# A change to a kernel

A Trainium2 kernel in raw Bass. Each change is traced through the code before it is run; then its result is given, and at the end why.

## The inputs

From the reference program:

~~~python
kernel_name = 'mk_gps_d1_gnn_r32_a1e355'
~~~

The reference program's inputs, by name, type and shape:

~~~text
x: float32 [3125, 256]
src: int32 [50000]
dst: int32 [50000]
edge_weight: float32 [50000]
L0_gnn_W: float32 [512, 256]
L0_gnn_b: float32 [256]
L0_mix_w_qkv: float32 [768, 256, 5]
L0_mix_bn_gamma: float32 [768]
L0_mix_bn_beta: float32 [768]
L0_mix_w_dw: float32 [768, 1, 5]
L0_mix_w_pw: float32 [768, 32, 1]
L0_mix_w_res: float32 [256, 512, 1]
L0_mix_b_res: float32 [256]
L0_ffn_Wr: float32 [256, 8]
L0_ffn_br: float32 [8]
L0_ffn_ln_g: float32 [8, 256]
L0_ffn_ln_b: float32 [8, 256]
L0_ffn_W1: float32 [8, 256, 1024]
L0_ffn_b1: float32 [8, 1024]
L0_ffn_W2: float32 [8, 1024, 256]
L0_ffn_b2: float32 [8, 256]
~~~

## The kernel

This version passes the check below. Parts that the changes do not touch are left out, as marked.

~~~python
from contextlib import ExitStack
import numpy as np
import concourse.bass as bass
from concourse import mybir
ALU = mybir.AluOpType
ACT = mybir.ActivationFunctionType
AX = mybir.AxisListType.X
F32 = mybir.dt.float32
BF16 = mybir.dt.bfloat16
F16 = mybir.dt.float16
I32 = mybir.dt.int32
I16 = mybir.dt.int16
ds = bass.ds
N, C, E = 3125, 256, 50000
T = 125
NT = N // T
EC = E // T
KC = 20
NK = EC // KC
GE = 32
NQ = GE
NF = 4
CODE = 0x1000
ROW = 0xFFF
TOP = 0x3000
LOW = 0x3FFF
EG = 8
BG = 128 // GE
KG = (KC * T + 2 * NT * (GE - 1)) // GE
assert NK * KC == EC and KG <= 128
GM = (EC * T + NT * (GE - 1)) // GE
EB = -(-GM // BG)
SB = -(-GM // EG)
EU = SB + NT - 1
EN = 2 * EU
UP = 228
RS = 8
RL = 3
BQ = 100
assert SB <= 2 * BQ and EU <= UP and UP % 12 == 0
SPARE = 2 * BQ * EG
MID = float(KG * GE // 2)
Q3 = 768
OC = Q3 // 128
NG = 16
TC = 500
NE, H = 8, 1024
TB = (2 * N + NE * 127) // 128
ZG = NE + 2
ZW = C + ZG
LA = [0, 3, 6, 9, 12, 13]
LN_ = 3
WIDE = 6
ROUND = 12582912.0
CEIL = 127.0 / 128 - 0.5 + 1.0 / 256
FLOOR = -0.5 + 1.0 / 256
SR = 8
YB = 5
AHEAD = 10
EARLY = 3
G0 = OC * 7
G1 = G0 + 9
GT = 16
GH = 6
SEG = NT + 3
def up(n):
    return (n - 1.0) / n - 0.5 + 0.5 / n
def down(n):
    return -0.5 + 0.5 / n
LN_EPS = 1e-5
MAXNORM = float(np.float32(1.0 - 1e-5))
REACH = float(np.arctanh(np.float64(MAXNORM)))
MIN_NORM = 1e-15
ATT_EPS = 1e-15
GR = 2 * RS
def need(eng, sem, count):
    if isinstance(count, int) and count <= 0:
        return
    eng.wait_ge(sem, count)
def over(eng, count, ring, body, ahead=0, peel=1):
    last = (count - ahead) // ring
    for t in range(min(peel * ring, count)):
        body(t, t % ring, t // ring)
    if last > peel:
        with eng.Fori(peel, last) as i:
            for s in range(ring):
                body(i * ring + s, s, i)
    for t in range(max(peel, last) * ring, count):
        body(t, t % ring, t // ring)
def tiles_to(k):
    return AHEAD + min((NT - AHEAD) * k // (NK - 1), NT - AHEAD)
def third(t):
    return (t + 1) // 3
def mark(seg):
    return G1 + (EU - GT - G1) * seg // SEG
def build(nc, io):
    with ExitStack() as ctx:
        def sb(name, shape, dt=F32):
            return ctx.enter_context(nc.sbuf_tensor(name, shape, dt))
        def sem(name):
            return ctx.enter_context(nc.semaphore(name))
        A = sb("arena_a", [128, OC * N])
        CC = sb("arena_c", [128, NT * C + 2 * N + GR * C])
        D = sb("arena_d", [128, 4 * H])
        ED = sb("arena_e", [128, 4 * H])
        X = sb("x", [128, NT, C])
# ... lines 107 to 110 left out
        small = sb("small", [128, 1500])
        bn = sb("bn", [128, 50 * OC])
        def cutter(area):
            at = [0]
            def cut(n, dt=F32):
                a = area[:, at[0]:at[0] + n]
                at[0] += n
                return a if dt == F32 else a.bitcast(dt)
            return cut
        HC = A[:, :].rearrange("p (j n) -> p j n", j=OC)
        W1 = A[:, 0:NE * 2 * H].rearrange("p (e k h) -> p e k h", e=NE, k=2)
        b2s = A[:, NE * 2 * H:NE * 2 * H + NE * C].rearrange("p (e c) -> p e c", e=NE)
        ACC = CC[0:T, 2 * N:2 * N + NT * C].rearrange("p (t c) -> p t c", t=NT)
        S = CC[:, 0:2 * N]
        HT = S.rearrange("p (k n) -> p k n", k=2)
        R = CC[:, NT * C + 2 * N:]
        ring = R.rearrange("p (g c) -> p g c", g=GR)
        W2 = CC[:, 0:NE * 8 * C].rearrange("p (e k c) -> p e k c", e=NE, k=8)
        cut = cutter(small)
        iota, ident, ones = [cut(128) for _ in range(3)]
        pcol = cut(1)
# ... lines 132 to 146 left out
        prod = A[0:T, 0:NT * EC // 2].bitcast(F16).rearrange("p (t c k) -> p t c k", t=NT, c=KC)
        cut = cutter(A[:, NT * EC // 2:])
        same = cut((KC - 1) * EC // 2, BF16)[0:T, :].rearrange("p (s n) -> p s n", s=KC - 1)
        tile_c = cut(EC // 2, BF16)[0:T, :]
        pc = cut(EC)[0:T, :]
        e_q = cut(EC // 2, BF16)[0:T, :]
        member = A[0:T, NT * EC:NT * EC + NT * EC // 2].bitcast(BF16).rearrange("p (t c k) -> p t c k", t=NT, c=KC)
        cut = cutter(A)
        hotq = [cut(NQ * KC // 2, BF16)[0:T, :].rearrange("p (a q c) -> p a q c", q=NQ, c=2) for _ in range(2)]
        hotf = [cut(NF * NQ * KC // 2, BF16)[0:T, :].rearrange("p (a n c) -> p a n c", n=NF * NQ, c=2) for _ in range(2)]
        cut = cutter(A[:, 15000:])
        src_i, dst_i = [cut(EC, I32)[0:T, :] for _ in range(2)]
        w_e, src_f, tile_f, e1 = [cut(EC)[0:T, :] for _ in range(4)]
        w_bits = w_e.bitcast(I32)
        zero = S[:, 3750:3750 + SPARE // BQ * GE * NF // 2]
        cut = cutter(A[:, 15000:])
        hotp = [cut(64 * KC, BF16)[0:T, :].rearrange("p (a n c) -> p a n c", n=128, c=4) for _ in range(2)]
        hb = [cut(C)[0:T, :] for _ in range(2)]
        ybuf = [cut(C)[0:T, :] for _ in range(2)] + [R[0:T, 2700 + C * s:2700 + C * s + C] for s in range(YB - 2)]
        cut = cutter(ED)
        field = cut(NF * EC // 2, BF16)[0:T, :].rearrange("p (f c) -> p f c", f=NF)
        iota_c = cut(128 * 4 // 2, BF16)[0:T, :].rearrange("p (n c) -> p n c", c=4)
        staged = cut(NK * GE * NF // 2)
        ebase = staged[0:T, 0:NT * NK // 2].bitcast(F16)
        stage = staged.bitcast(BF16).rearrange("p (k n) -> p k n", k=NK)
        didx = cut(NK, I32)
        keep_on = cut((NK - 1) * NT // 2 + 1, BF16)[:, 0:(NK - 1) * NT].rearrange("p (k t) -> p k t", t=NT)
        carry = [cut(GE * NF // 2, BF16)[0:NT, :] for _ in range(2)]
        gfirst_t = cut(NK)[0:NT, :]
        cut = cutter(ED[:, 3700:])
        trow, srow, nrow = [cut(n, I32) for n in (UP // 4, UP // 3, UP // 3)]
        cut = cutter(A[:, 11500:])
        iota_u, ubase, usb = [cut(UP) for _ in range(3)]
        ustep, ufrac, uneed = [cut(UP // 2, BF16)[0:NT, :] for _ in range(3)]
        usel = cut(UP, BF16).rearrange("p (q u) -> p q u", q=2)
        udiag = cut(3 * NT)[0:NT, :].rearrange("p (k t) -> p k t", k=3)
        ucol = cut(3)[0:NT, :]
        utile, uneed_f, upack = [cut(UP)[0:1, :] for _ in range(3)]
        place_hot = A[0:NT, 10000:10000 + NK * 64].bitcast(BF16).rearrange("p (k n) -> p k n", k=NK)
        cut = cutter(ED)
        recs_raw = cut(4 * 128 * NF // 2, BF16)[0:BQ, :].rearrange("p (q e f) -> p q e f", q=2, f=NF)
        wcols = cut(2 * UP)
        gix = cut(4 * BQ, I32)
        rowb = cut(UP, BF16)
        cut = cutter(ED)
        code = [cut(2 * UP, I32) for _ in range(2)]
        code += [a[:, 0:2 * UP].bitcast(I32) for a in (ED[:, 2108:2656], ED[:, 2656:3656])]
        cut = cutter(ED)
        hot = [cut(T * 4, BF16).rearrange("p (n c) -> p n c", c=8) for _ in range(2)]
        cut = cutter(ED[:, 2656:])
        sel = [cut(T) for _ in range(SR)]
        cut = cutter(R)
        cut(2 * EC)
        gcmp = cut(NK * NT).rearrange("p (k t) -> p k t", k=NK)
        in_tile, in_chunk = [cut(NT * NK) for _ in range(2)]
        assert 2 * EC + 3 * NK * NT <= 2700
        cut = cutter(R[:, GR * C - 256:])
        ident_b, tri_b, ones_b = [cut(64, BF16) for _ in range(3)]
        ident_h = cut(64, F16)
        cut = cutter(R)
        pa, pb = [cut(EC)[0:T, :] for _ in range(2)]
        cut = cutter(R)
        bits = [cut(EC, I32)[0:T, :] for _ in range(3)] + [w_bits]
        codes = [field[:, f, :].bitcast(I16) for f in range(NF)]
        e_p = bn[0:T, 40:40 + EC // 2].bitcast(BF16)
        cut = cutter(D)
        ng, gcum, gcum2, gfirst, koff, delta = [cut(NT * NK) for _ in range(6)]
        tot_b = cut(NT * NK // 2, BF16)[0:T, :]
        dest, over_, spare, keep = [cut(NK) for _ in range(4)]
        dumped = cut(NK)
        nblk, bcum = [cut(NT) for _ in range(2)]
        u3 = cut(3 * NT).rearrange("p (k t) -> p k t", k=3)
        ucum = cut(NT)
        cut = cutter(D)
        wq = cut(2 * Q3).rearrange("p (k c) -> p k c", k=2)
        bd = cut(OC * 128).rearrange("p (j c) -> p j c", j=OC)
        wres = cut(4 * C).rearrange("p (k c) -> p k c", k=4)
        bres = cut(C)[0:T, :]
        iota_g = D[:, 4096 - T * 4:4096].bitcast(BF16).rearrange("p (n c) -> p n c", c=8)
        cut = cutter(D)
        oT = [cut(500).rearrange("p (k n) -> p k n", k=4) for _ in range(2)]
        osq = cut(512)[0:T, :]
        cut = cutter(bn)
        dw, gamma, beta, bna, bnb, bnt = [cut(OC) for _ in range(6)]
        bst = cut(42 * OC).rearrange("p (j i k) -> p j i k", j=OC, i=7)
        bmv = cut(2 * OC).rearrange("p (j k) -> p j k", j=OC)
        cut = cutter(S)
        ab = [cut(2 * Q3)[0:T, :] for _ in range(2)]
        den = [cut(512)[0:T, :] for _ in range(2)]
        rden, vr = [cut(512)[0:T, :] for _ in range(2)]
        o = [cut(512)[0:T, :] for _ in range(2)]
        ksum = cut(NG)[0:T, :]
        cut = cutter(D)
        zT = [cut(2 * T).rearrange("p (k n) -> p k n", k=2) for _ in range(2)]
        cut = cutter(D)
        lists = [cut(LN_ * 256, BF16)[0:T, :].rearrange("p (a n c) -> p a n c", a=LN_, c=4) for _ in range(2)]
        owner = [cut(LN_ * 6 * TB, BF16)[0:T, :].rearrange("p (a f b c) -> p a f b c", a=LN_, f=3, c=4) for _ in range(2)]
# ... lines 244 to 246 left out
        emin = cut(NE)[0:T, :]
        cut = cutter(D)
        gel = [cut(H) for _ in range(2)]
        W1b = [a.rearrange("p (k h) -> p k h", k=2) for a in (D[:, 2 * H:4 * H], ED[:, 0:2 * H])]
        xsb = [ED[:, 2880 + ZW * s:2880 + ZW * s + ZW] for s in range(4)]
        cut = cutter(node)
        xeT = [cut(2 * 128).rearrange("p (k n) -> p k n", k=2) for _ in range(2)]
        ysb = [cut(C) for _ in range(2)]
        cut = cutter(ED)
        lg, oh1, oh2, cand, t1, t2 = [cut(200)[0:T, :].rearrange("p (t e) -> p t e", t=NT) for _ in range(6)]
        cs, pos, logit0 = [cut(200)[0:T, :] for _ in range(3)]
        m1, m2, i1, i2, e21, den1 = [cut(NT)[0:T, :] for _ in range(6)]
        sl = cut(2 * NT)[0:T, :].rearrange("p (t c) -> p t c", t=NT)
        bexp, bend, adj8 = [cut(NE)[0:T, :] for _ in range(3)]
        bcmp = cut(TB * NE)[0:1, :].rearrange("p (b e) -> p b e", b=TB)
        brow = cut(TB)[0:1, :]
        slot_b = sl.rearrange("p t c -> p (t c)")
        slot_f = cut(2 * NT)[0:T, :]
        wrap = cut(200)[0:T, :]
        msum_b = cut(100, BF16)[0:T, :]
        assert NE * 2 * H + NE * C <= OC * N
        cut = cutter(bn)
        fetch, home = [cut(TB, I32) for _ in range(2)]
        lcol, ocol = [cut(TB) for _ in range(2)]
        gates = sb("gates", [128, ZG * NT])[0:T, :].rearrange("p (t e) -> p t e", t=NT)
        rz, zbias = gates[:, :, NE], gates[:, :, NE + 1]
        wcol = cut(4)
        pone, ppad = [cut(1) for _ in range(2)]
        expert_row = CC[:, NE * 8 * C:NE * 8 * C + TB].bitcast(I32)
        ps = ctx.enter_context(nc.psum_tensor("ps", [128, 8, 512], F32))
        psf = ps[:, :, :].rearrange("p b n -> p (b n)")
        def unit_sums(u):
            return ps[0:T, 6 + u % 2, 0:C]
        ld_src, ld_edges, ld_w, ld_bd = sem("ld_src"), sem("ld_edges"), sem("ld_w"), sem("ld_bd")
        ld_x = [sem(f"ld_x{u}") for u in range(5)]
        ld_g = sem("ld_g")
        zeroed, bd_zeroed = sem("zeroed"), sem("bd_zeroed")
        filled = sem("filled")
        pool_c = sem("pool_c")
        dve_step, pool_step = sem("dve_step"), sem("pool_step")
        row_in = sem("row_in")
        row_out = sem("row_out")
        act_go = sem("act_go")
        mix_added, m_gb = sem("mixing_added"), sem("m_gb")
        mixed = sem("mixed")
        ft_ready, f2_ready = sem("ft_ready"), sem("f2_ready")
        e_tile, e_mem, e_pairs, e_field = sem("edge_tiles"), sem("edge_members"), sem("edge_pairs"), sem("edge_fields")
        e_part, e_read, e_place = sem("edge_partial_groups"), sem("edge_places_read"), sem("edge_first_places")
        e_left, e_carry = sem("edge_groups_left"), sem("edge_groups_carried")
        e_offs = sem("edge_offsets")
        e_bits = sem("edge_weight_bits")
        e_cnt, e_totb, e_pre = sem("edge_counts"), sem("edge_counts_copied"), sem("edge_prefixes")
        e_groups, e_small = sem("edge_groups"), sem("edge_tile_totals")
        e_prod, e_slot = sem("edge_products"), sem("edge_slots_summed")
        e_dest, e_hot, e_mm, e_stage = sem("edge_dest"), sem("edge_hot"), sem("edge_sort_mm"), sem("edge_staged")
        e_scat, e_tr, e_rec = sem("edge_scattered"), sem("edge_transposed"), sem("edge_records")
        u_steps, u_mm, u_rows = sem("unit_steps"), sem("unit_mm"), sem("unit_rows")
        landed, freed = sem("superblocks_landed"), sem("superblocks_free")
        ln_ready, hb_ready = sem("ln_ready"), sem("hb_ready")
        tp_done, tp_evac = sem("tp_done"), sem("tp_evac")
        y_mm, y_ready, acc_ready, acc_init = sem("y_mm"), sem("y_ready"), sem("acc_ready"), sem("acc_init")
        y_out = [sem(f"y_stored{k}") for k in range(YB)]
        qk_mm, qk_act, qk_dve = sem("qk_mm"), sem("qk_act"), sem("qk_dve")
        bn_ready, hc_ready, bd_ready = sem("bn_ready"), sem("hc_ready"), sem("bd_ready")
        p_h, p_s, a_h, a_s, a_root = sem("mix_h"), sem("mix_s"), sem("mix_h_out"), sem("mix_s_out"), sem("mix_root")
        v_eps, a_den, v_at = sem("mix_eps"), sem("mix_den"), sem("mix_attention")
        p_tr, a_oT, a_sq, p_ft, a_out = sem("mix_tr"), sem("mix_oT"), sem("mix_sq"), sem("mix_ft"), sem("mix_out")
        recs_in = sem("recs_in")
        gix_ready = sem("gix_ready")
        gth = [sem(f"gathered{k}") for k in range(GR)]
        hot_ready, selm, g_mm, g_acc = sem("selection_hot"), sem("selection_ready"), sem("g_mm"), sem("g_acc")
        n_x, n_v, n_p = sem("node_rows"), sem("node_stats"), sem("node_rows_of_pool")
        z_tr, z_T, z_lg = sem("z_tr"), sem("z_T"), sem("z_lg")
# ... lines 320 to 334 left out
        def _(sp):
# ... lines 336 to 352 left out
            for t in range(NT):
                sp.wait_ge(y_ready, t + 1)
                sp.dma_start(y_t[:, t, :], ybuf[t % YB]).then_inc(y_out[t % YB], 16)
                if t == AHEAD + 4:
# ... lines 357 to 361 left out
                    sp.dma_start(beta, io["bn_beta"]).then_inc(ld_w, 16)
                    sp.dma_start(wres, io["w_resT"].rearrange("(k p) c -> p k c", p=128)).then_inc(ld_w, 16)
                    sp.dma_start(bres, io["b_res"].partition_broadcast(T)).then_inc(ld_w, 16)
            sp.wait_ge(e_scat, 16 * NK)
# ... lines 366 to 368 left out
            for a in range(4):
                sp.dma_start(bd[32 * a:32 * a + 32, :, 32 * a:32 * a + 32],
                             io["w_pwT"].rearrange("k (j a c) -> k j a c", j=OC, a=4)[:, :, a, :]).then_inc(ld_bd, 16)
            def load_w2(e):
                sp.dma_start(W2[:, e, :, :], io["W2"][e]).then_inc(w2_in, 16)
            sp.wait_ge(u_rows, 1)
            left = {}
            for s in range(SB):
                d = s - (RS - RL)
                if d >= 0:
# ... lines 379 to 383 left out
                    sp.sem_inc(freed, 1)
                for b in range(2 * s, min(2 * s + 2, EB)):
                    sp.wait_ge(gth[b % GR], 16 * (b // GR + 1))
                sp.sem_inc(landed, 1)
# ... lines 388 to 414 left out
        def _(pool):
            P = nc.gpsimd
            count = [0]
            def chain(ins):
                count[0] += 1
                ins.then_inc(pool_step, 1)
                pool.wait_ge(pool_step, count[0])
# ... lines 422 to 471 left out
            for k in range(YB):
                pool.wait_ge(y_out[k], 16 * len(range(k, NT, YB)))
            pool.wait_ge(gix_ready, 1)
            for b in range(EB):
# ... lines 476 to 480 left out
                pool.indirect_dma_start(ring[:, b % GR, :], None, io["y_d"],
                                        bass.IndirectOffsetOnAxis(gix[:, at:at + 1], 0)).then_inc(gth[b % GR], 16)
            pool.wait_ge(g_acc, EU)
            pool.wait_ge(mixed, 1)
            for t in range(2, NT, 3):
# ... lines 486 to 495 left out
            def fetch_tokens(b):
                need(pool, m_xt, b - 3)
                need(pool, m_wc, b - 3)
                pool.indirect_dma_start(xsb[b % 4], None, io["z_d"],
                                        bass.IndirectOffsetOnAxis(fetch[:, b:b + 1], 0)).then_inc(xs_in[b % 4], 16)
# ... lines 501 to 513 left out
        def _(pe):
# ... lines 515 to 519 left out
            for d in range(1, KC):
                lo = NK * d if d > 1 else 0
                nc.tensor.matmul(ps[0:T, 3, lo:EC], ident_b[0:T, 0:T], same[:, d - 1, lo:EC], start=(d == 1), stop=False)
            pe.wait_ge(e_totb, 1)
# ... lines 524 to 526 left out
            def turn(t):
                pe.wait_ge(hb_ready, t + 1)
                need(pe, tp_evac, t - 1)
                for k in range(2):
                    mm = nc.tensor.transpose(ps[:, 4 - 2 * (t % 2), 128 * k:128 * k + T],
                                             hb[t % 2][:, 128 * k:128 * k + 128], ident[0:T, 0:T])
                mm.then_inc(tp_done, 1)
            def nodes(t):
                pe.wait_ge(tp_evac, t + 1)
                need(pe, y_ready, t - 2)
                need(pe, acc_ready, t - 2)
                for k in range(2):
                    mm = nc.tensor.matmul(ps[0:T, 5 + t % 3, :], HT[:, k, T * t:T * t + T], gnn2[:, k, :], start=(k == 0), stop=(k == 1))
                mm.then_inc(y_mm, 1)
            def tile(t):
                if t + 1 < NT:
                    turn(t + 1)
                nodes(t)
# ... lines 545 to 583 left out
            psb = psf[:, 0:256].bitcast(BF16)
            for q in range(2):
                for j in range(2):
                    at = 128 * (2 * q + j)
                    mm = nc.tensor.transpose(psb[:, at:at + BQ], recs_raw[:, q, 128 * j:128 * j + 128, 0], ident_b[0:BQ, 0:BQ])
            mm.then_inc(e_tr, 1)
            pe.wait_ge(u_rows, 1)
            pe.wait_ge(y_ready, NT)
            pe.wait_ge(acc_ready, NT)
            for f in range(NF):
                for j in range(2):
                    for q in range(2):
                        mm = nc.tensor.matmul(ps[:, (1, 2, 5, 6)[f], UP * j:UP * j + UP], recs_raw[:, q, 128 * j:128 * j + 128, f],
                                              usel[0:BQ, q, :], start=(q == 0), stop=(q == 1))
            mm.then_inc(e_tr, 1)
            pe.wait_ge(e_rec, 3)
            blocks = {}
            def sum_edges(u):
                if u % 3 == 0:
                    packed = pe.value_load(srow[0:1, u // 3:u // 3 + 1], min_val=0, max_val=2 ** 24 - 1)
                    for i in range(3):
                        blocks[u + i] = pe.compute_val((packed >> 8 * i) & 255)
                s = blocks.pop(u)
                at = nc.s_assert_within(pe.compute_val((s & (RS - 1)) * 2), 0, GR - 2,
                                        skip_runtime_bounds_check_because="three bits, doubled")
                pe.wait_ge(landed, pe.compute_val(s + 1))
                pe.wait_ge(selm, 2 * u + 2)
                need(pe, g_acc, u - 1)
                for j in range(2):
                    mm = nc.tensor.matmul(unit_sums(u), sel[(2 * u + j) % SR], ring[:, ds(at + j, 1), :].rearrange("p a c -> p (a c)"),
                                          start=(j == 0), stop=(j == 1))
                mm.then_inc(g_mm, 1)
            pe.wait_ge(ld_w, 16 * 11)
            def project(n):
                i, j = n // OC, n % OC
                w = min(TC, N - i * TC)
                need(pe, qk_act, n - OC + 1)
                for k in range(2):
                    mm = nc.tensor.matmul(ps[:, j, 0:w], wq[:, k, 128 * j:128 * j + 128], HT[:, k, i * TC:i * TC + w],
                                          start=(k == 0), stop=(k == 1))
                mm.then_inc(qk_mm, 1)
            for n in range(7 * OC):
                project(n)
                sum_edges(n)
            for u in range(G0, G1):
                sum_edges(u)
            def channel_rows(t):
                pe.wait_ge(hc_ready, OC)
                pe.wait_ge(qk_act, OC * 7)
                need(pe, a_h, t)
                for j in range(OC):
                    mm = nc.tensor.transpose(psf[0:T, 128 * j:128 * j + 128], HC[:, j, T * t:T * t + T], ident)
                mm.then_inc(p_h, 1)
            def channel_sums(t):
                pe.wait_ge(bd_ready, 1)
                need(pe, a_s, t)
                for j in range(OC):
                    mm = nc.tensor.matmul(psf[0:T, 1024 + 128 * j:1152 + 128 * j], HC[:, j, T * t:T * t + T], bd[:, j, :],
                                          start=True, stop=True)
                mm.then_inc(p_s, 1)
            def mix_transpose(t):
                pe.wait_ge(v_at, 5 * (t + 1))
                need(pe, a_oT, t)
                for k in range(4):
                    mm = nc.tensor.transpose(ps[:, 4, 128 * k:128 * k + T], o[t % 2][:, 128 * k:128 * k + 128], ident[0:T, 0:T])
                mm.then_inc(p_tr, 1)
            def mix_out(t):
                pe.wait_ge(a_oT, t + 1)
                need(pe, a_out, t)
                for k in range(4):
                    mm = nc.tensor.matmul(ps[0:T, 5, 0:C], oT[t % 2][:, k, :], wres[:, k, :],
                                          start=(k == 0), stop=(k == 3))
                mm.then_inc(p_ft, 1)
            for s in range(SEG):
                lo, hi = mark(s), mark(s + 1)
                cut4 = [lo + (hi - lo) * q // 4 for q in range(5)]
                if s < NT:
                    channel_rows(s)
                for b in range(cut4[0], cut4[1]):
                    sum_edges(b)
                if s < NT:
                    channel_sums(s)
                for b in range(cut4[1], cut4[2]):
                    sum_edges(b)
                if 2 <= s < NT + 2:
                    mix_transpose(s - 2)
                for b in range(cut4[2], cut4[3]):
                    sum_edges(b)
                if s >= 3:
                    mix_out(s - 3)
                for b in range(cut4[3], cut4[4]):
                    sum_edges(b)
            for u in range(EU - GT, EU):
                sum_edges(u)
            pe.wait_ge(g_acc, EU)
            def logits(t):
                pe.wait_ge(z_T, t + 1)
                for k in range(2):
                    mm = nc.tensor.matmul(ps[0:T, 7, NE * t:NE * (t + WIDE)], zT[t % 2][:, k, :],
                                          Wr[:, k, :].unsqueeze(1).to_broadcast([128, WIDE, NE]), start=(k == 0), stop=(k == 1))
                mm.then_inc(z_lg, 1)
            def token_transposes(t):
                if t % 3 == 2:
                    pe.wait_ge(n_p, third(t))
                else:
                    pe.wait_ge(n_x, t + 1 - third(t))
                need(pe, z_T, t - 1)
                for k in range(2):
                    mm = nc.tensor.transpose(ps[:, t % 2, 128 * k:128 * k + T], X[0:T, t, 128 * k:128 * k + 128], ident[0:T, 0:T])
                mm.then_inc(z_tr, 1)
# ... lines 694 to 702 left out
            nc.tensor.matmul(ps[0:T, 0, 0:200], late, msum_b, start=True, stop=True).then_inc(prefixed, 1)
            for g in range(len(LA) - 1):
                pe.wait_ge(l_hot, g + 1)
                pe.wait_ge(l_own, g + 1)
                pe.wait_ge(l_tile, g + 1)
                for i in range(4 * LA[g], min(4 * LA[g + 1], 2 * NT)):
                    a = i // 4 - LA[g]
                    mm = nc.tensor.matmul(ps[:, 2, 0:2 * TB], lists[g % 2][:, a, :, i % 4],
# ... lines 711 to 715 left out
            def ex_x(b, s, r):
                need(pe, m_xn, b + 1)
                need(pe, m_xe, 2 * b)
                for k in range(2):
                    mm = nc.tensor.transpose(ps[:, 6, 128 * k:128 * k + 128], xsb[s][:, 128 * k:128 * k + 128], ident)
                mm.then_inc(m_xt, 1)
            def ex_1(b, s):
                need(pe, m_xe, 2 * (b + 1))
                need(pe, m_w1, b + 1)
                need(pe, m_ge, b - 1)
                for j in range(8):
                    for k in range(2):
                        mm = nc.tensor.matmul(psf[:, 1024 * s + 128 * j:1024 * s + 128 * j + 128],
                                              W1b[s][:, k, 128 * j:128 * j + 128], xeT[s][:, k, :],
                                              start=(k == 0), stop=(k == 1))
                mm.then_inc(m_g1, 1)
            def ex_2(b, s, e):
                need(pe, m_ge, b + 1)
                need(pe, m_y, b - 1)
                out = ps[:, 4 + s, 0:C]
                for k in range(8):
                    mm = nc.tensor.matmul(out, gel[s][:, 128 * k:128 * k + 128], W2[:, ds(e, 1), k, :], start=(k == 0), stop=(k == 7))
                mm.then_inc(m_g2, 1)
            def expert_of(b):
                return pe.value_load(expert_row[0:1, ds(b, 1)], min_val=0, max_val=NE - 1)
            ex_x(0, 0, 0)
            def experts(b, s, r):
                ex_1(b, s % 2)
                if not isinstance(b, int) or b + 1 < TB:
                    ex_x(b + 1, (s + 1) % 4, r + (s + 1) // 4)
                if isinstance(b, int) and b == 1:
                    pe.wait_ge(w2_in, 16 * NE)
                if not isinstance(b, int) or b >= 1:
                    ex_2(b - 1, (s + 1) % 2, expert_of(b - 1))
# ... lines 750 to 752 left out
        def _(act):
# ... lines 754 to 763 left out
            def make_h(t):
                need(act, tp_done, t - 1)
                nc.scalar.activation(hb[t % 2], X[0:T, t, :], ACT.Identity, bias=hbias[:, t:t + 1],
                                     scale=scl[:, t:t + 1]).then_inc(hb_ready, 1)
            def turn_out(t):
                if t == 5:
                    act.wait_ge(filled, 16)
                act.wait_ge(tp_done, t + 1)
                nc.scalar.activation(HT[:, :, T * t:T * t + T],
                                     ps[:, 4 - 2 * (t % 2), 0:256].rearrange("p (k n) -> p k n", k=2)[:, :, 0:T],
                                     ACT.Copy).then_inc(tp_evac, 1)
            def nodes_out(t):
                act.wait_ge(y_mm, t + 1)
                need(act, y_out[t % YB], 16 * (t // YB))
                nc.scalar.activation(ybuf[t % YB], ps[0:T, 5 + t % 3, C:2 * C], ACT.Copy, scale=rs1[:, t:t + 1]).then_inc(y_ready, 1)
                nc.scalar.activation(ACC[:, t, :], ps[0:T, 5 + t % 3, 0:C], ACT.Copy, scale=rs1[:, t:t + 1]).then_inc(acc_ready, 1)
            def tile(t):
                if t + 2 < NT:
                    make_h(t + 2)
                if t + 1 < NT:
                    turn_out(t + 1)
                nodes_out(t)
            def stage_out(k):
                act.wait_ge(e_mm, k + 1)
                nc.scalar.activation(stage[:, k, :].rearrange("p (e f) -> p f e", f=NF),
                                     ps[:, k % 2, 0:NF * NQ].rearrange("p (f q) -> p f q", f=NF), ACT.Copy).then_inc(e_stage, 1)
            make_h(0)
            make_h(1)
            turn_out(0)
            for t in range(AHEAD):
                tile(t)
            def carry_out(k):
                act.wait_ge(e_left, k + 1)
                nc.scalar.activation(carry[k % 2].rearrange("p (f e) -> p f e", f=NF),
                                     ps[0:NT, 3, 0:NF * NQ].rearrange("p (e f) -> p f e", f=NF), ACT.Copy).then_inc(e_carry, 1)
            for k in range(NK):
                stage_out(k)
                for t in range(tiles_to(k), tiles_to(k + 1)):
                    tile(t)
                if k + 1 < NK:
                    carry_out(k)
            act.wait_ge(e_scat, 16 * NK)
            act.dma_start(recs_raw.rearrange("p q e f -> p q (e f)")[:, 1, :],
                          io["rec_d"][0:SPARE, :].rearrange("(q p g) n -> p q (g n)", q=2, p=BQ)[:, 1, :]).then_inc(recs_in, 16)
            act.wait_ge(gix_ready, 1)
            act.wait_ge(e_rec, 3)
            def select(b):
                if b >= EN:
                    return
                act.wait_ge(hot_ready, b // 8 + 1)
                need(act, g_mm, (b - SR) // 2 + 1)
                nc.scalar.activation(sel[b % SR], hot[b // 8 % 2][:, :, b % 8], ACT.Copy, scale=wcols[:, b:b + 1]).then_inc(selm, 1)
            def project_out(n):
                i, j = n // OC, n % OC
                w = min(TC, N - i * TC)
                act.wait_ge(qk_mm, n + 1)
                nc.scalar.activation(HC[:, j, i * TC:i * TC + w], ps[:, j, 0:w], ACT.Copy).then_inc(qk_act, 1)
            AH = 6
            for b in range(AH):
                select(b)
            for n in range(7 * OC):
                project_out(n)
                for b in range(2 * n, 2 * n + 2):
                    select(b + AH)
            act.wait_ge(row_in, 4)
            nc.scalar.activation(bnt, bnt, ACT.Sqrt).then_inc(row_out, 1)
            act.wait_ge(bn_ready, 1)
            for j in range(OC):
                nc.scalar.activation(HC[:, j, :], HC[:, j, :], ACT.Relu, bias=bnb[:, j:j + 1],
                                     scale=bna[:, j:j + 1]).then_inc(hc_ready, 1)
                for b in range(2 * G0 + 3 * j, 2 * G0 + 3 * j + 3):
                    select(b + AH)
            def rows_out(t):
                act.wait_ge(p_h, t + 1)
                need(act, v_at, 5 * (t - 1))
                h = psf[0:T, 0:Q3]
                nc.scalar.activation(ab[t % 2][:, 0:Q3], h, ACT.Copy)
                need(act, a_s, t)
                nc.scalar.activation(squares, h, ACT.Square, accum_out=sq_h[:, t:t + 1]).then_inc(a_h, 1)
            def sums_out(t):
                act.wait_ge(p_s, t + 1)
                s2 = psf[0:T, 1024:1024 + Q3]
                v_out = ab[t % 2][:, Q3:].rearrange("p (g c) -> p g c", g=8)
                v_in = s2.rearrange("p (g c) -> p g c", g=8)
                nc.scalar.activation(v_out[:, :, 0:64], v_in[:, :, 0:64], ACT.Relu)
                nc.scalar.activation(v_out[:, :, 64:96], v_in[:, :, 64:96], ACT.Copy)
                act.wait_ge(a_h, t + 1)
                nc.scalar.activation(squares, s2, ACT.Square, accum_out=sq_s[:, t:t + 1]).then_inc(a_s, 1)
                act.wait_ge(a_s, t + 1)
                nc.scalar.activation(root[:, t:t + 1], sq_h[:, t:t + 1], ACT.Sqrt, bias=sq_s[:, t:t + 1]).then_inc(a_root, 1)
            def denominators(t):
                act.wait_ge(v_eps, t + 1)
                nc.scalar.activation(den[t % 2].rearrange("p (g c) -> p g c", g=NG),
                                     ab[t % 2].rearrange("p (g c) -> p g c", g=NG)[:, :, 64:96], ACT.Identity,
                                     bias=epsc[:, t:t + 1]).then_inc(a_den, 1)
            def mix_copy(t):
                act.wait_ge(p_tr, t + 1)
                need(act, p_ft, t - 1)
                nc.scalar.activation(oT[t % 2], ps[:, 4, :].rearrange("p (k n) -> p k n", k=4)[:, :, 0:T], ACT.Copy).then_inc(a_oT, 1)
                need(act, a_sq, t)
                nc.scalar.activation(osq, o[t % 2], ACT.Square, accum_out=o2[:, t:t + 1]).then_inc(a_sq, 1)
            def mix_store(t):
                act.wait_ge(p_ft, t + 1)
                nc.scalar.activation(HC[0:T, 0:4, T * t:T * t + C // 4],
                                     ps[0:T, 5, 0:C].rearrange("p (q c) -> p q c", q=4), ACT.Copy).then_inc(a_out, 1)
            for s in range(SEG):
                lo, hi = mark(s), mark(s + 1)
                cut4 = [lo + (hi - lo) * q // 4 for q in range(5)]
                if 1 <= s < NT + 1:
                    denominators(s - 1)
                for b in range(2 * cut4[0], 2 * cut4[1]):
                    select(b + AH)
                if s < NT:
                    rows_out(s)
                for b in range(2 * cut4[1], 2 * cut4[2]):
                    select(b + AH)
                if s < NT:
                    sums_out(s)
                for b in range(2 * cut4[2], 2 * cut4[3]):
                    select(b + AH)
                if 2 <= s < NT + 2:
                    mix_copy(s - 2)
                for b in range(2 * cut4[3], 2 * cut4[4]):
                    select(b + AH)
                if s >= 3:
                    mix_store(s - 3)
            act.wait_ge(a_sq, NT)
            nc.scalar.activation(tmpa, o2, ACT.Sqrt).then_inc(row_out, 1)
            for t in range(NT):
                if t % 4 == 3:
                    for b in range(2 * (EU - GT + t // 4), 2 * (EU - GT + t // 4) + 2):
                        select(b + AH)
                act.wait_ge(ft_ready, t + 1)
                if t % 8 == 3:
# ... lines 898 to 904 left out
            nc.scalar.activation(tmpb, tmpa, ACT.Tanh).then_inc(row_out, 1)
            for b in range(2 * (EU - GT + GH) + AH, EN):
                select(b)
            for t in range(NT):
                act.wait_ge(z_tr, t + 1)
                need(act, z_lg, t - 1)
                nc.scalar.activation(zT[t % 2], ps[:, t % 2, 0:256].rearrange("p (k n) -> p k n", k=2)[:, :, 0:T], ACT.Copy).then_inc(z_T, 1)
                if t == NT - 2:
                    act.wait_ge(row_in, 6)
# ... lines 914 to 917 left out
            nc.scalar.activation(e21, e21, ACT.Exp).then_inc(row_out, 1)
            for g in range(len(LA) - 1):
                n = LA[g + 1] - LA[g]
                act.wait_ge(l_hot, g + 1)
                nc.scalar.activation(owner[g % 2][:, 0:n, 1, :, :], owner[g % 2][:, 0:n, 0, :, :], ACT.Copy, scale=pone[0:T, :]).then_inc(l_own, 1)
            def gelu(b, s, r):
                need(act, m_g1, b + 1)
                need(act, m_gb, 3 * (b + 1))
                need(act, m_g2, b - 1)
                for j in range(8):
                    ins = nc.scalar.activation(gel[s % 2][:, 128 * j:128 * j + 128],
                                               psf[:, 1024 * (s % 2) + 128 * j:1024 * (s % 2) + 128 * j + 128], ACT.Gelu,
                                               bias=b1c[s % 2][:, j:j + 1])
                ins.then_inc(m_ge, 1)
                if not isinstance(b, int) or b >= 1:
                    y_copy(b - 1, (s + 3) % 4)
            def y_copy(b, s):
                need(act, m_g2, b + 1)
                need(act, m_wc, b + 1)
                need(act, added, 16 * (b - 1))
                nc.scalar.activation(ysb[s % 2], ps[:, 4 + s % 2, 0:C], ACT.Copy, scale=wcol[:, s:s + 1]).then_inc(m_y, 1)
            over(act, TB, 4, gelu)
            y_copy(TB - 1, (TB - 1) % 4)
        @block.vector
        def _(v):
            V = nc.vector
            count = [0]
            def chain(ins):
                count[0] += 1
                ins.then_inc(dve_step, 1)
                v.wait_ge(dve_step, count[0])
# ... lines 949 to 980 left out
            def layer_aggr():
                chain(V.tensor_tensor(tmpa, stats[:, :, 2], stats[:, :, 5], ALU.add))
                V.tensor_tensor(mean_, stats[:, :, 1], stats[:, :, 4], ALU.add)
                chain(V.tensor_tensor(tmpb, stats[:, :, 1], stats[:, :, 4], ALU.subtract))
                chain(V.scalar_tensor_tensor(tmpb, tmpb, 0.25, tmpb, ALU.mult, ALU.mult))
                chain(V.tensor_scalar(mean_, mean_, 0.5, None, ALU.mult))
                chain(V.scalar_tensor_tensor(var_, tmpa, 1.0 / C, tmpb, ALU.mult, ALU.add))
# ... lines 988 to 1004 left out
            chain(V.tensor_scalar(nrm, tmpb, MIN_NORM, None, ALU.max))
            chain(V.tensor_scalar(tmpb, nrm, MAXNORM, None, ALU.min))
            V.tensor_scalar(cc_, tmpb, -1.0, 1.0, ALU.mult, ALU.add)
            chain(V.tensor_scalar(tmpa, tmpb, 1.0, None, ALU.add))
# ... lines 1009 to 1054 left out
            def slots(lo, hi):
                cols = slice(KC * lo, KC * hi)
                chain(V.tensor_scalar(pa.rearrange("p (k c) -> p k c", k=NK)[:, lo:hi, :],
                                      ps[0:T, 3, 0:EC].rearrange("p (c k) -> p k c", c=KC)[:, lo:hi, :], MID, None, ALU.add))
                chain(V.tensor_scalar(pb[:, cols], pa[:, cols], 1.0 / GE, down(GE), ALU.mult, ALU.add))
                chain(V.tensor_scalar(e_p[:, cols], pb[:, cols], ROUND, -ROUND, ALU.add, ALU.add))
                chain(V.scalar_tensor_tensor(e_q[:, cols], e_p[:, cols], -float(GE), pa[:, cols], ALU.mult, ALU.add))
# ... lines 1062 to 1075 left out
            def unit_rows():
                v.wait_ge(u_mm, 1)
                V.tensor_scalar(ubase, ps[:, 3, 0:UP], float(T), None, ALU.mult)
                V.tensor_scalar(utile, ps[0:1, 3, 0:UP], NT - 1.0, None, ALU.min)
                V.tensor_tensor(uneed_f, iota_u[0:1, :], ps[0:1, 4, 0:UP], ALU.add)
                chain(V.tensor_tensor(usb, iota_u, ps[:, 3, UP:2 * UP], ALU.subtract))
                chain(V.tensor_scalar(usb, usb, SB - 1.0, None, ALU.min))
                V.tensor_scalar(usel[:, 0, :], usb, pcol, None, ALU.is_equal)
                V.tensor_scalar(usel[:, 1, :], usb, pcol2, None, ALU.is_equal)
# ... lines 1085 to 1125 left out
            HB = NT // 2
            def bias(lo, hi):
                V.tensor_tensor(ACC[:, lo:hi, :], ACC[:, lo:hi, :], bg[0:T, :].unsqueeze(1).to_broadcast([T, hi - lo, C]),
                                ALU.add).then_inc(acc_init, 1)
# ... lines 1130 to 1139 left out
            def unpack(f):
                raw = ps[:, (1, 2, 5, 6)[f], 0:2 * UP].bitcast(I16).rearrange("p (n h) -> p n h", h=2)[:, :, 1]
                return V.tensor_scalar(code[f], raw, -float(CODE), 0.0, ALU.add, ALU.max)
            for f in (1, 0, 2):
                unpack(f)
# ... lines 1145 to 1154 left out
            def hots(n):
                if 8 * n >= EN:
                    return
                need(v, selm, min(8 * (n - 1), EN))
                V.tensor_tensor(hot[n % 2], rowb[:, 8 * n:8 * n + 8].unsqueeze(1).to_broadcast([128, T, 8]), iota_g,
                                ALU.is_equal).then_inc(hot_ready, 1)
# ... lines 1161 to 1165 left out
            def digits(u):
                if u % 4 or u >= EU:
                    return
                packed = v.value_load(trow[0:1, u // 4:u // 4 + 1], min_val=0, max_val=32 ** 4 - 1)
                for i in range(min(4, EU - u)):
                    rows[u + i] = v.compute_val((packed >> 5 * i) & 31)
            def add_sums(u):
# ... lines 1173 to 1178 left out
                v.wait_ge(g_mm, u + 1)
                need(v, g_acc, u)
                V.tensor_tensor(part, part, unit_sums(u), ALU.add).then_inc(g_acc, 1)
                digits(u + 1)
                if u % 4 == 1:
                    hots(u // 4 + 2)
            def project_stats(n):
                i, j = n // OC, n % OC
                w = min(TC, N - i * TC)
                v.wait_ge(qk_act, n + 1)
                V.bn_stats(bst[:, j, i, :], HC[:, j, i * TC:i * TC + w]).then_inc(qk_dve, 1)
            for n in range(7 * OC):
                if n >= 1:
                    project_stats(n - 1)
                if n == 2 * OC:
                    v.wait_ge(ld_w, 16 * 11)
                    v.wait_ge(ld_bd, 64)
                    for j in range(OC):
                        ins = V.tensor_scalar(bd[:, j, :], bd[:, j, :], dw[:, j:j + 1], None, ALU.mult)
                    ins.then_inc(bd_ready, 1)
                add_sums(n)
            project_stats(7 * OC - 1)
            v.wait_ge(qk_dve, OC * 7)
            for j in range(OC):
                ins = V.bn_aggr(bmv[:, j, :], bst[:, j, :, :].rearrange("p i k -> p (i k)"))
            chain(ins)
# ... lines 1205 to 1209 left out
            V.tensor_tensor(bnb, beta, bnb, ALU.subtract).then_inc(bn_ready, 1)
            for b in range(G0, G1):
                add_sums(b)
            def shrink(t):
                v.wait_ge(a_root, t + 1)
                V.tensor_scalar(epsc[:, t:t + 1], root[:, t:t + 1], ATT_EPS / REACH, ATT_EPS, ALU.mult, ALU.max).then_inc(v_eps, 1)
            def grouped(a):
                return a.rearrange("p (g c) -> p g c", g=NG)
            def key_sums(t):
                v.wait_ge(a_s, t + 1)
                need(v, v_at, 5 * t)
                V.tensor_reduce(ksum, grouped(ab[t % 2])[:, :, 32:64], AX, ALU.add).then_inc(v_at, 1)
            def inverses(t):
                v.wait_ge(a_den, t + 1)
                V.reciprocal(rden, den[t % 2]).then_inc(v_at, 1)
            def values(t):
                v.wait_ge(v_at, 5 * t + 2)
                V.tensor_tensor(grouped(vr), grouped(rden), grouped(ab[t % 2])[:, :, 64:96], ALU.mult).then_inc(v_at, 1)
            def queries(t):
                v.wait_ge(v_at, 5 * t + 3)
                V.tensor_tensor(grouped(rden), grouped(vr), grouped(ab[t % 2])[:, :, 0:32], ALU.mult).then_inc(v_at, 1)
            def products(t):
                v.wait_ge(v_at, 5 * t + 4)
                need(v, p_tr, t - 1)
                need(v, a_sq, t - 1)
                V.tensor_tensor(grouped(o[t % 2]), grouped(rden), ksum.unsqueeze(2).to_broadcast([T, NG, 32]), ALU.mult).then_inc(v_at, 1)
# ... lines 1236 to 1265 left out
            chain(V.reciprocal(tmpa, tmpa))
            chain(V.tensor_scalar(tmpa, tmpa, REACH, 1.0, ALU.mult, ALU.min))
            chain(V.tensor_tensor(cc_, cc_, tmpa, ALU.mult))
            v.wait_ge(a_out, NT)
            bres4 = bres.rearrange("p (q c) -> p q c", q=4)
            for t in range(NT):
# ... lines 1272 to 1281 left out
            chain(V.reciprocal(tmpa, tmpa))
            chain(V.tensor_scalar(tmpb, tmpb, MAXNORM, None, ALU.min))
            chain(V.tensor_tensor(tmpb, tmpb, tmpa, ALU.mult))
            v.wait_ge(ft_ready, NT)
# ... lines 1286 to 1293 left out
            for u in range(done + 1 + GH, EU):
                add_sums(u)
            v.wait_ge(g_acc, EU)
            def row_stats(t):
                if t % 3 == 2:
                    v.wait_ge(n_p, third(t))
                else:
                    v.wait_ge(n_x, t + 1 - third(t))
                V.bn_stats(stats[:, t, :], X[0:T, t, :]).then_inc(n_v, 1)
# ... lines 1303 to 1339 left out
            def best(values, m, idx, hot):
                chain(V.tensor_reduce(m, values, AX, ALU.max))
                chain(V.tensor_tensor(t1, values, m.unsqueeze(2).to_broadcast(lift), ALU.is_equal))
                chain(V.scalar_tensor_tensor(t1, t1, -100.0, eidx, ALU.mult, ALU.add))
                chain(V.tensor_reduce(idx, t1, AX, ALU.min))
                chain(V.tensor_tensor(hot, eneg, idx.unsqueeze(2).to_broadcast(lift), ALU.is_equal))
            best(lg, m1, i1, oh1)
# ... lines 1347 to 1372 left out
            def columns(a, g):
                n = LA[g + 1] - LA[g]
                return a[:, 4 * LA[g]:4 * LA[g + 1]].rearrange("p (a c) -> p a c", c=4).unsqueeze(2), n
            def slot_lists(g):
                need(v, l_mm, g - 1)
                sp_, n = columns(slot_p, g)
                V.tensor_tensor(lists[g % 2][:, 0:n, :, :], sp_.to_broadcast([T, n, 128, 4]),
                                iota_4.unsqueeze(1).to_broadcast([T, n, 128, 4]), ALU.is_equal)
                sq_, n = columns(slot_q, g)
                V.tensor_tensor(owner[g % 2][:, 0:n, 0, :, :], sq_.to_broadcast([T, n, TB, 4]),
                                iota_4[:, 0:TB, :].unsqueeze(1).to_broadcast([T, n, TB, 4]), ALU.is_equal).then_inc(l_hot, 1)
            def slot_tiles(g):
                v.wait_ge(l_hot, g + 1)
                tb_, n = columns(tile_b, g)
                V.tensor_tensor(owner[g % 2][:, 0:n, 2, :, :], owner[g % 2][:, 0:n, 0, :, :], tb_.to_broadcast([T, n, TB, 4]),
                                ALU.mult).then_inc(l_tile, 1)
            def gate_columns():
                v.wait_ge(row_out, 10)
                chain(V.tensor_scalar(den1, e21, 1.0, None, ALU.add))
                chain(V.reciprocal(wgt1, den1))
                V.tensor_tensor(wgt2, wgt1, e21, ALU.mult).then_inc(gate_w, 1)
            def block_experts():
                chain(V.tensor_tensor(bcmp, iota[0:1, 0:TB].unsqueeze(2).to_broadcast([1, TB, NE]),
                                      bend[0:1, :].unsqueeze(1).to_broadcast([1, TB, NE]), ALU.is_ge))
                chain(V.tensor_reduce(brow, bcmp, AX, ALU.add))
                chain(V.tensor_scalar(expert_row[0:1, :], brow, NE - 1.0, None, ALU.min))
                v.sem_inc(tok_slots, 1)
            for g in range(len(LA) - 1):
                slot_lists(g)
                slot_tiles(g)
                if g == 0:
                    gate_columns()
                if g == 2:
                    block_experts()
            v.wait_ge(l_mm, len(LA) - 1)
            chain(V.tensor_copy(ocol, ps[:, 2, 0:TB]))
            chain(V.scalar_tensor_tensor(lcol, ps[:, 2, TB:2 * TB], float(T), ocol, ALU.mult, ALU.add))
# ... lines 1410 to 1432 left out
            def add_bias(b, s):
                e = v.value_load(expert_row[0:1, ds(b, 1)], min_val=0, max_val=NE - 1)
                need(v, m_y, b + 1)
                V.scalar_tensor_tensor(ysb[s % 2], b2s[:, ds(e, 1), :].rearrange("p e c -> p (e c)"), wcol[:, s:s + 1], ysb[s % 2],
                                       ALU.mult, ALU.add).then_inc(m_bias, 1)
            def normalise(s, r):
                v.wait_ge(xs_in[s], 16 * (r + 1))
                V.tensor_scalar(xsb[s][:, 0:C], xsb[s][:, 0:C], xsb[s][:, C + NE:C + NE + 1], xsb[s][:, C + NE + 1:ZW],
                                ALU.mult, ALU.add).then_inc(m_xn, 1)
# ... lines 1442 to 1445 left out
            def expert_v(b, s, r):
                if not isinstance(b, int) or b + 1 < TB:
                    expert_in(b + 1, (s + 1) % 4)
                if not isinstance(b, int) or b + 2 < TB:
                    normalise((s + 2) % 4, r + (s + 2) // 4)
                if isinstance(b, int) and b == 1:
                    v.wait_ge(b_in, 16)
                if not isinstance(b, int) or b >= 1:
                    add_bias(b - 1, (s + 3) % 4)
            over(v, TB, 4, expert_v, ahead=2)
            add_bias(TB - 1, (TB - 1) % 4)
INPUTS = ["x", "src", "dst", "edge_weight", "gnn_W", "gnn_b", "w_qT", "bn_gamma", "bn_beta", "w_dw", "w_pwT",
          "w_resT", "b_res", "Wr", "br", "ln_gT", "ln_bT", "W1", "b1T", "W2", "b2"]
def kernel(x, src, dst, edge_weight, L0_gnn_W, L0_gnn_b, L0_mix_w_qkv, L0_mix_bn_gamma, L0_mix_bn_beta,
# ... lines 1460 to 1463 left out
    def by_chunk(a):
        return np.asarray(a).reshape(OC, 128).T
    values = [x, src, dst, edge_weight, L0_gnn_W, L0_gnn_b, np.asarray(L0_mix_w_qkv)[:, :, 2].T,
              by_chunk(L0_mix_bn_gamma), by_chunk(L0_mix_bn_beta), by_chunk(np.asarray(L0_mix_w_dw)[:, 0, 2]), np.asarray(L0_mix_w_pw)[:, :, 0].T,
# ... lines 1468 to 1472 left out
    for name, value in zip(INPUTS, values):
        a = np.ascontiguousarray(value)
        arrays["in_" + name] = a
        io[name] = nc.dram_tensor("in_" + name, a.shape, mybir.dt.from_np(a.dtype), kind="ExternalInput").ap()
    io["out"] = nc.dram_tensor("out", (N + 128, C), F32, kind="ExternalOutput").ap()
    io["y_d"] = nc.dram_tensor("y_d", (N, C), F32, kind="Internal").ap()
    io["rec_d"] = nc.dram_tensor("rec_d", (SPARE + NK * 128, GE * NF), BF16, kind="Internal").ap()
    io["z_d"] = nc.dram_tensor("z_d", (N, ZW), F32, kind="Internal").ap()
    build(nc, io)
    return run_bass_kernel_spmd(nc, [arrays], core_ids=[0]).results[0]["out"][0:N]
~~~

## The check

Each version is built for the chip and then run in the instruction-level simulator with its race detector on. The run must end, and the outputs must be finite and agree with the reference within bounds. A version can fail by a data race, a semaphore race, a deadlock, NaN or inf, wrong values, a read of memory that it has not written, or a refusal by the build. The simulator fills memory that was never written with NaN and refuses most reads of bytes that still belong to an earlier tile.

## Change 1, to the kernel above

~~~diff
--- before.py
+++ after.py
@@ -54,7 +54,7 @@
 ROUND = 12582912.0
 CEIL = 127.0 / 128 - 0.5 + 1.0 / 256
 FLOOR = -0.5 + 1.0 / 256
-SR = 8
+SR = 12
 YB = 5
 AHEAD = 10
 EARLY = 3
@@ -194,7 +194,10 @@
         cut = cutter(ED)
         hot = [cut(T * 4, BF16).rearrange("p (n c) -> p n c", c=8) for _ in range(2)]
         cut = cutter(ED[:, 2656:])
-        sel = [cut(T) for _ in range(SR)]
+        sel = [cut(T) for _ in range(8)]
+        cut = cutter(ED[:, 2108:2656])
+        sel += [cut(T) for _ in range(4)]
+        assert len(sel) == SR
         cut = cutter(R)
         cut(2 * EC)
         gcmp = cut(NK * NT).rearrange("p (k t) -> p k t", k=NK)
@@ -275,8 +278,9 @@
         expert_row = CC[:, NE * 8 * C:NE * 8 * C + TB].bitcast(I32)
         ps = ctx.enter_context(nc.psum_tensor("ps", [128, 8, 512], F32))
         psf = ps[:, :, :].rearrange("p b n -> p (b n)")
+        mix_sum = ps[0:T, 3, C:2 * C]
         def unit_sums(u):
-            return ps[0:T, 6 + u % 2, 0:C]
+            return ps[0:T, 6 + u % 2 if u < G0 else 5 + (u - G0) % 3, 0:C]
         ld_src, ld_edges, ld_w, ld_bd = sem("ld_src"), sem("ld_edges"), sem("ld_w"), sem("ld_bd")
         ld_x = [sem(f"ld_x{u}") for u in range(5)]
         ld_g = sem("ld_g")
@@ -608,7 +612,7 @@
                                         skip_runtime_bounds_check_because="three bits, doubled")
                 pe.wait_ge(landed, pe.compute_val(s + 1))
                 pe.wait_ge(selm, 2 * u + 2)
-                need(pe, g_acc, u - 1)
+                need(pe, g_acc, u - 1 if u < G0 else u - 2)
                 for j in range(2):
                     mm = nc.tensor.matmul(unit_sums(u), sel[(2 * u + j) % SR], ring[:, ds(at + j, 1), :].rearrange("p a c -> p (a c)"),
                                           start=(j == 0), stop=(j == 1))
@@ -625,6 +629,7 @@
             for n in range(7 * OC):
                 project(n)
                 sum_edges(n)
+            pe.wait_ge(qk_act, OC * 7)
             for u in range(G0, G1):
                 sum_edges(u)
             def channel_rows(t):
@@ -637,6 +642,7 @@
             def channel_sums(t):
                 pe.wait_ge(bd_ready, 1)
                 need(pe, a_s, t)
+                need(pe, a_out, t - 3)
                 for j in range(OC):
                     mm = nc.tensor.matmul(psf[0:T, 1024 + 128 * j:1152 + 128 * j], HC[:, j, T * t:T * t + T], bd[:, j, :],
                                           start=True, stop=True)
@@ -649,9 +655,10 @@
                 mm.then_inc(p_tr, 1)
             def mix_out(t):
                 pe.wait_ge(a_oT, t + 1)
+                need(pe, a_s, min(t + 4, NT))
                 need(pe, a_out, t)
                 for k in range(4):
-                    mm = nc.tensor.matmul(ps[0:T, 5, 0:C], oT[t % 2][:, k, :], wres[:, k, :],
+                    mm = nc.tensor.matmul(mix_sum, oT[t % 2][:, k, :], wres[:, k, :],
                                           start=(k == 0), stop=(k == 3))
                 mm.then_inc(p_ft, 1)
             for s in range(SEG):
@@ -818,7 +825,7 @@
                 w = min(TC, N - i * TC)
                 act.wait_ge(qk_mm, n + 1)
                 nc.scalar.activation(HC[:, j, i * TC:i * TC + w], ps[:, j, 0:w], ACT.Copy).then_inc(qk_act, 1)
-            AH = 6
+            AH = 8
             for b in range(AH):
                 select(b)
             for n in range(7 * OC):
@@ -865,7 +872,7 @@
             def mix_store(t):
                 act.wait_ge(p_ft, t + 1)
                 nc.scalar.activation(HC[0:T, 0:4, T * t:T * t + C // 4],
-                                     ps[0:T, 5, 0:C].rearrange("p (q c) -> p q c", q=4), ACT.Copy).then_inc(a_out, 1)
+                                     mix_sum.rearrange("p (q c) -> p q c", q=4), ACT.Copy).then_inc(a_out, 1)
             for s in range(SEG):
                 lo, hi = mark(s), mark(s + 1)
                 cut4 = [lo + (hi - lo) * q // 4 for q in range(5)]
~~~

### Trace

1. The hunks in order.
- `SR` goes from 8 to 12.
- `sel` keeps eight tiles at ED 2656..3655 and gains four at ED 2108..2607.
- `mix_sum` is bank 3, columns 256..511. `unit_sums` becomes banks 5, 6, 7 from u = G0.
- The `g_acc` wait becomes u-2 from G0.
- PE gains `qk_act` >= 42 before unit G0.
- `channel_sums` gains `a_out` t-3, and `mix_out` gains `a_s` min(t+4, NT).
- `mix_out` and `mix_store` move to `mix_sum`.
- `AH` goes from 6 to 8.

2. Constants. OC = 6, G0 = 42, G1 = 51. GM = 50775//32 = 1586, so SB = 199, EU = 223, EN = 446. SEG = 28, and mark(s) = 51 + 156*s//28, which ends at 207. A segment holds 5 or 6 units.

3. Do the new `sel` tiles fit, and whose bytes are they? 4*125 = 500 words in a 548-word slice. In ED, `recs_raw` takes 0..1023, `wcols` 1024..1479, `gix` 1480..1879 and `rowb` 1880..2107, so none is touched. `hot` is at 0..999. The overlapped item is `code[2]`, 2108..2563. Old `sel[0..3]` overlap `code[3]` at 2656 in the same manner. ACT passes `act.wait_ge(e_rec, 3)` before any select, and `select(8)`, the first to write a new tile, also waits `hot_ready` >= 2. VectorE is strict FIFO, and the `hots` that raise it also overwrite `code[0]` and `code[1]` at 0..911. The code readers at lines 1145 to 1154 are left out; what is printed puts the new write behind both signals.

4. Older tenants of 2108..2607 are `staged` (to 2335), `didx`, `keep_on` (2356..2593) and the head of `carry[0]`. ACT has passed `stage_out(19)`, which waits `e_mm` 20, and then `e_scat` 16*NK. That closes the matmuls and the scatters. Later tenants (`bcmp`, `brow`, `slot_f`, `wrap`) belong to the router phase, after the `g_acc` EU waits. Lines 244 to 246 are left out and are not guessed at.

5. Ring reuse. `select(b)` overwrites the tile of b-12, whose reader is unit (b-12)//2, and waits `g_mm` >= (b-12)//2 + 1. b = 12 waits 1; b = 109 waits 49, with tile 97 read by unit 48; b = 445 waits 217, with tile 433 read by unit 216. PE reads `sel[(2u+j) % 12]` after `selm` 2u+2. Each new tile spans 128 partitions and is fully written by the activation, so nothing unwritten is read.

6. Are all b selected exactly once? Prelude 0..7; projection loop 8..91; Relu loop 2*42+8 = 92 to 109; segments 2*51+8 = 110 to 421; tail 422..433 (t = 3..23); the last range starts at 2*213+8 = 434. No gap.

7. Unit banks across the change. u = 42 writes bank 5, last written by `project` j = 5; the added `pe.wait_ge(qk_act, OC * 7)` has ACT finished with it, and the stats read HC in SBUF. u = 43 writes bank 6, last used by u = 40, and waits `g_acc` >= 41, which is exactly unit 40 added. u = 44 uses bank 7 after u = 41 and waits 42. u = 45 uses bank 5 after u = 42 and waits 43. u = 222 follows 219 and waits 220. Below G0 the distance is 2 with wait u-1. VectorE reads unit u only after `g_mm` u+1, via the same helper.

8. Bank 3 sharing. `channel_sums` spans psf 1024..1791: bank 2 whole and bank 3 columns 0..255. `mix_sum` uses 256..511, so the bytes are disjoint but the bank is common, and the Trainium skill's PSUM page makes PE against ACT there a collision whatever the columns. Four pairs arise.
- `mix_out(t)` writes in segment t+3, after `channel_sums(t+3)`. ACT's reads by `sums_out(t+3)` end at `a_s` t+4, which is awaited. For t = 24, min(28, 25) = 25 is the last read.
- `channel_sums(t)` follows `mix_out(t-4)`, whose reader is `mix_store(t-4)`, ending at `a_out` t-3. It is awaited: at t = 4 the count is 1, at t = 24 it is 21.
- `mix_out(t)` against `mix_store(t-1)` is closed by `a_out` t.
- ACT reads `mix_sum` after `p_ft` t+1 and `s2` after `p_s` t+1.

9. Can a start flag spoil a sum in bank 3? `start=True` clears the bits of the bank, not data. `channel_sums` consists of single start/stop matmuls, and the four matmuls of `mix_out` are consecutive on PE, with no other write to bank 3 between them. Both kinds of result survive until read.

10. Do the new waits close a cycle? `mix_out(s-3)` at PE's cut4[3] waits for `sums_out(s)`. Before that, ACT runs selects to b = 2c+7 with c = cut4[2], needing `g_mm` c-2, which PE has passed. `rows_out(s)` needs `v_at` 5(s-1), but `mix_transpose(s-2)` on PE already waited for that at cut4[2]. `channel_sums(s)` waits for `mix_store(s-4)` in ACT segment s-1. The selects before it need `g_mm` hi-2, also behind PE. `mix_store(s-4)` waits `p_ft` s-3 from PE's previous segment. Both edges point backwards.

11. Does `AH` = 8 demand a `hot` too soon? `hots(n)` issues in `add_sums(4n-7)`. For b = 2c+7 the unit needed is at most c-4, which in a segment precedes lo, since cut4[2] is at most lo+3. In the projection loop ACT step n needs at most unit n-3. Conversely `hots` at unit u waits `selm` 2u+6, and select 2u+5 needs only `g_mm` u-3. Start: `select(8)` needs `hots(1)`, whose own `selm` need is 0; its issuing line is left out.

12. Tail: at t = 23 ACT selects 432 and 433, needing `hots(54)`, issued in `add_sums(209)`, where the older lead needed only unit 205. VectorE's placing of unit 209 against its wait for ACT's row sums is in left-out lines 1272 to 1293, so this stays unverified. The printed ACT pattern of one unit per t % 4 == 3, with GH = 6, suits a mirrored VectorE loop that reaches 209 by t = 11. PE can supply it, since `selm` 420 is met inside the segments. No printed line shows a cycle.

13. Weighing. No printed line leaves an access open or closes a cycle. The riskiest new access is `mix_sum` in bank 3 beside ACT's read of the channel sums, closed by `need(pe, a_s, min(t + 4, NT))` one way and `need(pe, a_out, t - 3)` the other. The residual doubts are the unseen tail order of VectorE (a possible hang) and the unseen readers of `code[2]`. The forecast is a pass.

Verdict before the run: it passes the check (chance of passing: 87 in 100).

### Result

The version passed the check. It also gave the right result on a Trainium2 chip.

## Why change 1 passed

A near version failed with a data race:

~~~text
PsumBankConflict: PSUM bank conflict (core 0): DVE READ(ps) and the earlier PE WRITE(ps) both use PSUM bank 6, partitions 0-31, and nothing orders them: the earlier instruction is PE instruction #635 and engine DVE is only synchronized with PE instructions through #631.
Prior Instruction I-5857 :  PE Matmult out=[dt.float32@ps_set+3328:[[4096, 125], [1, 256]]] in=[dt.float32@arena_c_set:R[PE_tmp_5855][[16746, 128], [1, 256]], dt.float32@arena_e_set+3031:[[4096, 128], [1, 125]]] start_tensor_calc=False stop_tensor_calc=True tile_size=(128, 128) tile_position=(0, 0)  update:S[g_mm]++1
[cut]
~~~

From that version to this one (the hunks that bear on the fault; 2 others are left out):

~~~diff
--- before.py
+++ after.py
@@ -56,5 +56,4 @@
 FLOOR = -0.5 + 1.0 / 256
 SR = 12
-SU = 4
 YB = 5
 AHEAD = 10
@@ -280,6 +279,7 @@
         ps = ctx.enter_context(nc.psum_tensor("ps", [128, 8, 512], F32))
         psf = ps[:, :, :].rearrange("p b n -> p (b n)")
+        mix_sum = ps[0:T, 3, C:2 * C]
         def unit_sums(u):
-            return ps[0:T, 6 + u % SU // 2, C * (u % 2):C * (u % 2) + C]
+            return ps[0:T, 6 + u % 2 if u < G0 else 5 + (u - G0) % 3, 0:C]
         ld_src, ld_edges, ld_w, ld_bd = sem("ld_src"), sem("ld_edges"), sem("ld_w"), sem("ld_bd")
         ld_x = [sem(f"ld_x{u}") for u in range(5)]
@@ -613,5 +613,5 @@
                 pe.wait_ge(landed, pe.compute_val(s + 1))
                 pe.wait_ge(selm, 2 * u + 2)
-                need(pe, g_acc, u - SU + 1)
+                need(pe, g_acc, u - 1 if u < G0 else u - 2)
                 for j in range(2):
                     mm = nc.tensor.matmul(unit_sums(u), sel[(2 * u + j) % SR], ring[:, ds(at + j, 1), :].rearrange("p a c -> p (a c)"),
@@ -642,4 +643,5 @@
                 pe.wait_ge(bd_ready, 1)
                 need(pe, a_s, t)
+                need(pe, a_out, t - 3)
                 for j in range(OC):
                     mm = nc.tensor.matmul(psf[0:T, 1024 + 128 * j:1152 + 128 * j], HC[:, j, T * t:T * t + T], bd[:, j, :],
@@ -654,7 +656,8 @@
             def mix_out(t):
                 pe.wait_ge(a_oT, t + 1)
+                need(pe, a_s, min(t + 4, NT))
                 need(pe, a_out, t)
                 for k in range(4):
-                    mm = nc.tensor.matmul(ps[0:T, 5, 0:C], oT[t % 2][:, k, :], wres[:, k, :],
+                    mm = nc.tensor.matmul(mix_sum, oT[t % 2][:, k, :], wres[:, k, :],
                                           start=(k == 0), stop=(k == 3))
                 mm.then_inc(p_ft, 1)
~~~

The easiest break is two units sharing a PSUM bank while PE runs ahead of VectorE. In the near version, `6 + u % SU // 2` with `C * (u % 2)` put units 0 and 1 into bank 6, in different columns. `need(pe, g_acc, u - SU + 1)` gives -2 for u = 1, so PE did not wait.

The message fits. Output offset 3328 is 6*512 + 256, the second half of bank 6, and the operand at 3031 is 2656 + 3*125, `sel[3]`, the second tile of unit 1. The reader is likely `add_sums(0)`, which has waited only for its own `g_mm` count.

This version gives each unit a bank alone: distance 2 before `G0`, distance 3 after. `need(pe, g_acc, u - 1 if u < G0 else u - 2)` then waits for exactly the unit that last used that bank; unit 43 waits for 41, which covers unit 40. Unit 42 is an exception: bank 5 was last used by `project`, and `pe.wait_ge(qk_act, OC * 7)` covers it. The third bank is free because `mix_sum` moved to bank 3, where `need(pe, a_out, t - 3)` and `need(pe, a_s, min(t + 4, NT))` keep PE off ACT's reads. The deciding rule, disjoint columns still conflict within a bank, stands in the Trainium skill's PSUM page; the message agrees with it, since it names only the bank and the partitions.

The trace in hindsight. The forecast was right. Step 7 decided it: each bank's last unit is matched with its `g_acc` count, and 43 against 40, 44 against 41 and 222 against 219 recount correctly. Step 8 applied the same bank rule to `mix_sum`; it left out `channel_sums(t)` against `sums_out(t-1)`, which the printed `need(pe, a_s, t)` closes. Steps 3, 4, 11 and 12 leaned on left-out lines, and step 12 guessed at a "mirrored VectorE loop". The passing run settles the tail hang doubt and shows no checker fault over `code[2]`; the right chip result agrees but proves no ordering by itself.

To carry over. When PSUM accumulators are re-spread over banks, find for each write the last use of that whole bank by another engine, whatever the columns, and check that the semaphore count waited for covers it.
